# A change to a kernel

A Trainium2 kernel in raw Bass. Each change is traced through the code before it is run; then its result is given, and at the end why.

## The inputs

From the reference program:

~~~python
kernel_name = 'mk_vit_tower_d2_tok_img1024_r4_b74220'
~~~

The reference program's inputs, by name, type and shape:

~~~text
x: float32 [16, 3, 96, 96]
L0_tok_W1: float32 [768, 256]
L0_tok_b1: float32 [256]
L0_tok_W2: float32 [256, 256]
L0_tok_b2: float32 [256]
L0_attn_qkv_w: float32 [256, 768]
L0_attn_qkv_b: float32 [768]
L0_attn_out_w: float32 [256, 256]
L0_attn_out_b: float32 [256]
L0_attn_w1: float32 [256, 1024]
L0_attn_b1: float32 [1024]
L0_attn_w2: float32 [1024, 256]
L0_attn_b2: float32 [256]
L0_attn_g1: float32 [256]
L0_attn_be1: float32 [256]
L0_attn_g2: float32 [256]
L0_attn_be2: float32 [256]
L0_ffn_shared_up: float32 [2, 128, 256]
L0_ffn_shared_down: float32 [2, 256, 128]
L0_ffn_routed_up: float32 [16, 128, 256]
L0_ffn_routed_down: float32 [16, 256, 128]
L0_ffn_router_w: float32 [16, 256]
L1_attn_Wq: float32 [256, 256]
L1_attn_bq: float32 [256]
L1_attn_Wk: float32 [256, 256]
L1_attn_bk: float32 [256]
L1_attn_Wv: float32 [256, 256]
L1_attn_bv: float32 [256]
L1_attn_Wo: float32 [256, 256]
L1_attn_bo: float32 [256]
L1_ffn_in_proj_w: float32 [4, 768, 256]
L1_ffn_in_proj_b: float32 [4, 768]
L1_ffn_out_proj_w: float32 [4, 256, 256]
L1_ffn_out_proj_b: float32 [4, 256]
L1_ffn_ln1_w: float32 [4, 256]
L1_ffn_ln1_b: float32 [4, 256]
L1_ffn_lin1_w: float32 [4, 1024, 256]
L1_ffn_lin1_b: float32 [4, 1024]
L1_ffn_lin2_w: float32 [4, 256, 1024]
L1_ffn_lin2_b: float32 [4, 256]
L1_ffn_ln2_w: float32 [4, 256]
L1_ffn_ln2_b: float32 [4, 256]
L1_ffn_gate_w: float32 [4, 256]
L1_ffn_gate_b: float32 [4]
~~~

## The kernel

This version passes the check below. Parts that the changes do not touch are left out, as marked.

~~~python
from collections import Counter
from contextlib import ExitStack
import numpy as np
import concourse.bass as bass
from concourse import mybir
F32 = mybir.dt.float32
F32R = mybir.dt.float32r
ALU = mybir.AluOpType
ACT = mybir.ActivationFunctionType
AX = mybir.AxisListType
P = 128
D = 256
C = D // P
IMAGES = 16
TOK = 36
HALVES = 2
HI = IMAGES // HALVES
NT = HI * TOK
HD = 16
HC = P // HD
PATCH = 768
KP = PATCH // P
FF = 1024
ROUTED, SHARED, TOPK = 16, 2, 4
EXPERTS, TOP2 = 4, 2
LN_EPS = 1e-5
ATTN_EPS = 1e-6
GROUPS = [(0, 3), (3, 3), (6, 2)]
SLOTS = 3
PITCH = SLOTS * TOK
MARGIN = (SLOTS - 1) * TOK
PADDED = MARGIN + HI * PITCH
TILE = 512
RING = 5
STAGES = 2
RT = 96
RB = NT // RT
UB = 4
WB = 4
HID = 8
def bias_columns():
    names = [("tok_b1", 2), ("tok_b2", 2), ("l0_qk_b", 4), ("l0_out_b", 2), ("l0_b1", 8), ("l0_b2", 2),
             ("g1", 2), ("be1", 2), ("g2", 2), ("be2", 2), ("l1_out_b", 2)]
    for e in range(EXPERTS):
        names += [(f"e{e}_qk_b", 4), (f"e{e}_out_b", 2), (f"e{e}_b1", 8), (f"e{e}_b2", 2),
                  (f"e{e}_g1", 2), (f"e{e}_be1", 2), (f"e{e}_g2", 2), (f"e{e}_be2", 2)]
    at, out = 0, {}
    for name, n in names:
        out[name] = (at, n)
        at += n
    return out, at
TOK_TILES = (PATCH + D) * D // (P * TILE)
ATT_ALONE = 4 * D * D // (P * TILE)
BLOCK_TILES = ATT_ALONE + 2 * D * FF // (P * TILE)
MOE_TILES = SHARED + ROUTED
ATT_TILES = [TOK_TILES] + [TOK_TILES + BLOCK_TILES + MOE_TILES + ATT_ALONE + e * BLOCK_TILES for e in range(EXPERTS)]
K_MEAN = 0
K_BLOCK = K_MEAN + P
K_DELTA = K_BLOCK + PITCH
K_IDENT = K_DELTA + TOK
K_FIRST = K_IDENT + P
K_EYE8 = K_FIRST + RB * ROUTED
K_ONES = K_EYE8 + HI
K_SHAPE = K_ONES + P
def shape_constants():
    k = np.zeros((P, K_SHAPE), np.float32)
    k[:, K_MEAN:K_MEAN + P] = 1.0 / D
    r = np.arange(PITCH)
    k[:PITCH, K_BLOCK:K_BLOCK + PITCH] = r[:, None] // TOK == r[None] // TOK
    k[:PITCH, K_DELTA:K_DELTA + TOK] = r[:, None] % TOK == np.arange(TOK)[None]
    k[:, K_IDENT:K_IDENT + P] = np.eye(P)
    k[:, K_FIRST:K_FIRST + RB * ROUTED] = np.arange(RB * ROUTED) % ROUTED != 0
    k[:HI, K_EYE8:K_EYE8 + HI] = np.eye(HI)
    k[:, K_ONES:K_ONES + P] = 1.0
    return k
def build_tower(nc, patches, weights, biases, vbias, hbias, router, gate, gate_b, constants, out, mixed):
    bcol, nbias = bias_columns()
    tiles = weights.shape[1] // TILE
    with ExitStack() as ctx:
        def sb(name, shape, dt=F32):
            return ctx.enter_context(nc.sbuf_tensor(name, shape, dt))
        def sem(name):
            return ctx.enter_context(nc.semaphore(name))
        u_ring = [ctx.enter_context(nc.psum_tensor(f"u_ring{i}", [P, TILE], F32)) for i in range(UB)]
        w_ring = [ctx.enter_context(nc.psum_tensor(f"w_ring{i}", [P, TILE], F32)) for i in range(WB)]
# ... lines 86 to 99 left out
        xr = sb("xr", [P, HALVES, C, NT])
# ... lines 101 to 132 left out
        with nc.sbuf_tensor("gb", [P, 2, NT], F32) as gb, \
                nc.sbuf_tensor("gth", [ROUTED, HALVES, NT], F32R) as gth, \
                nc.sbuf_tensor("gtl", [ROUTED, HALVES, NT], F32R) as gtl:
            pass
        qks = sb("qks", [P, C, 3, NT], F32R)
        with nc.sbuf_tensor("patch_raw", [P, HALVES, KP, NT], F32) as patch_raw, \
                nc.sbuf_tensor("patch_h", [P, HALVES, KP, NT], F32R) as patch_h, \
                nc.sbuf_tensor("patch_l", [P, HALVES, KP, NT], F32R) as patch_l:
            pass
        with nc.sbuf_tensor("head_products", [PITCH, 2, HD ** 3], F32) as head_products:
            pass
        qkx = sb("qkx", [P, HC, C, 3, NT], F32R)
        with nc.sbuf_tensor("av", [P, C, HC, NT], F32) as av:
# ... lines 146 to 156 left out
        patch_split = sem("patch_split")
        u_full, u_taken = sem("u_full"), sem("u_taken")
        d_full, d_taken = sem("d_full"), sem("d_taken")
        a_split = sem("a_split")
        norm_in = sem("norm_in")
# ... lines 162 to 188 left out
        flat = "p h c n -> p (h c n)"
        hb = xr[:].rearrange(flat)[:, 0:3 * D]
        hq = t2[0:PITCH].rearrange(flat)[:, 0:4 * D]
        hp = av[0:PITCH].rearrange("p c s n -> p (c s n)")[:, 0:HD ** 3]
        hv_p = head_products
        units = [(hv, g) for hv in range(HALVES) for g in range(len(GROUPS))]
        cube = [HD, HD, HD]
        SHARE = 6
        def value_products(u, heads):
            m, na = GROUPS[units[u][1]][1] * TOK, heads.stop - heads.start
            val = hq[0:m, D * (2 + u % 2):D * (3 + u % 2)].rearrange("p (b d) -> p d b", d=HD)
            shape = [m, na, HD, HD]
            return (hv_p[0:m, u % 2].rearrange("p (a d b) -> p a d b", a=HD, b=HD)[:, heads],
                    (h_s(u).rearrange("p (a b) -> p a b", b=HD)[:, heads].unsqueeze(2).to_broadcast(shape),
                     val.unsqueeze(1).to_broadcast(shape)))
        def h_s(u):
            return e_t[0:GROUPS[units[u][1]][1] * TOK, u % 2, 0:D]
        block = ctx.enter_context(nc.Block())
        def bc(name, i):
            return bias[:, bcol[name][0] + i:bcol[name][0] + i + 1]
        class Tally:
            def __init__(self, eng):
                self.eng, self.n = eng, Counter()
            def up(self, s, by=1):
                self.n[s.name] += by
                return s, by
            def more(self, s, by=1):
                self.n[s.name] += by
                self.eng.wait_ge(s, self.n[s.name])
            def own(self, s):
                self.eng.wait_ge(s, self.n[s.name])
            def room(self, s, used, size):
                if used >= size:
                    self.eng.wait_ge(s, used - size + 1)
        steps = [(hv, c, g) for hv in range(HALVES) for c in range(C) for g in range(len(GROUPS))]
        J, G = len(steps), len(GROUPS)
        ROUNDS = range(-2, J + 1)
        STAGE = {G - 3 + G * c: c for c in range(C)}
        PREPARE = {G - 2 + G * c: c for c in range(C)}
        N2_VAR = -1
        GATE_LOGITS = -2
        OUT_P = 2 * J // 3 + 1
        N1_VAR = OUT_P + 2
        FF_TILES = [("up", 0), ("up", 1), ("down", 0), ("up", 2), ("down", 1), ("down", 2), ("up", 3), ("down", 3)]
        LEAD, BETWEEN = 5, 3
        FF_REST = ([(1, i) for i in range(LEAD)]
                   + [(hv, i) for i in range(LEAD, len(FF_TILES)) for hv in range(HALVES)])
        FF_ORDER = [(0, i) for i in range(LEAD)] + FF_REST
        LATE = 2 * sum(way == "up" for way, _ in FF_TILES[BETWEEN:LEAD])
        made = [(hv, FF_TILES[i][1]) for hv, i in FF_ORDER if FF_TILES[i][0] == "up"]
        eaten = [(hv, FF_TILES[i][1]) for hv, i in FF_ORDER if FF_TILES[i][0] == "down"]
        aided = {blk: [i for i in range(ATT_TILES[blk] + ATT_ALONE + RING, ATT_TILES[blk] + BLOCK_TILES + RING - 1)
                       if i < tiles] for blk in range(1 + EXPERTS)}
        MOE_AHEAD, moe_tile = RING - 2, ATT_TILES[0] + BLOCK_TILES
        moe_aided = {e: moe_tile + e + MOE_AHEAD for e in range(1, MOE_TILES)}
        all_aided = list(range(STAGES)) + [i for blk in aided for i in aided[blk]] + list(moe_aided.values())
        EARLY = range(2, 1 + EXPERTS)
        def u_rounds(softmax, before, base):
            u, out = base + 2 * C, {}
            for j in ROUNDS:
                if 0 <= j + 1 < J:
                    u += 1
                    out["scores", steps[j + 1][:2]] = u
                u += softmax and 0 <= j < J
                if 0 <= j - 1 < J:
                    hv, c, g = steps[j - 1]
                    u += GROUPS[g][1]
                    out[hv, c] = u
                u += 2 * (j in STAGE) + HALVES * (before and j == N2_VAR) + (j == N1_VAR)
            return out, u + 2
        norm_u, ff_u = HALVES, HALVES * FF // P
        av_full = []
        banks_u = HALVES * C + 2 * norm_u
        for blk in range(1 + EXPERTS):
            products_at, banks_u = u_rounds(blk > 0, blk > 1, banks_u)
            av_full.append(products_at)
            banks_u += ff_u
            if blk == 0:
                banks_u += norm_u + HALVES * (SHARED + 2 * ROUTED) + 2 * norm_u
        @block.gpsimd
        def _(pool):
            def load(i):
                pool.dma_start(stage[:, i % STAGES], weights[:, TILE * i:TILE * (i + 1)]
                               ).then_inc(stage_dma[i % STAGES], 16)
            t = Tally(pool)
            def expand_v(c):
                for s in range(SLOTS):
                    r = slice(TOK * s, TOK * (s + 1))
                    g = sum(ni > s for _, ni in GROUPS)
                    to, come = (ap[:, 0:g].bitcast(F32).rearrange("p g (l d) -> p (g l) d", l=2)[:, :, P * c:P * (c + 1)]
                                for ap in (vm[r, s], vs[r]))
                    pool.dma_start(to, come).then_inc(v_dma[c], 16)
# ... lines 281 to 286 left out
            for i in range(tiles):
                if i == ATT_TILES[0] + 3:
                    pool.wait_ge(u_full, HALVES * C)
                    nc.gpsimd.memset(qkx[:].bitcast(F32), 0.0).then_inc(zeroed, 1)
                if i == ATT_TILES[1] - ATT_ALONE + RING:
# ... lines 292 to 304 left out
                if i in first_tile:
                    blk, part = first_tile[i]
                    if part == 0:
# ... lines 308 to 310 left out
                        t.more(v_split)
                        pool.wait_ge(u_taken, av_full[blk][0, 0])
                        expand_v(0)
                    else:
                        pool.wait_ge(u_taken, av_full[blk][0, 1])
                        expand_v(1)
                raw = stage[:, i % STAGES]
# ... lines 318 to 325 left out
                nc.gpsimd.tensor_tensor(wl[:, i % RING], raw, wh[:, i % RING].bitcast(F32),
                                        ALU.subtract).then_inc(w_ready, 1 + (i in all_aided))
                if i + STAGES < tiles and i + STAGES not in all_aided:
                    pool.wait_ge(w_ready, 2 * (i + 1))
                    load(i + STAGES)
        @block.sync
        def _(sp):
# ... lines 333 to 341 left out
            for n in range(1 + EXPERTS):
# ... lines 343 to 357 left out
                def extract(blk, hv, c):
                    sp.wait_ge(u_taken, av_full[blk][hv, c])
                    for s in range(HC):
                        r = slice(HD * s, HD * (s + 1))
                        sp.dma_start(t1[r, hv, c], av[r, c, s]).then_inc(av_dma[hv][c], 16)
                if n == 1:
                    sp.wait_ge(zeroed, 4)
                def expand(c, scored=None):
                    t.more(qk_split)
                    if scored:
                        sp.wait_ge(u_taken, scored)
                    for s in range(HC):
                        r = slice(HD * s, HD * (s + 1))
                        sp.dma_start(qkx[r, s, c].bitcast(F32), qks[r, c].bitcast(F32)).then_inc(qk_dma[c], 16)
# ... lines 372 to 393 left out
        def _(pe):
            t = Tally(pe)
            n = Counter()
            def u_bank():
                t.room(u_taken, n["u"], UB)
                n["u"] += 1
                return u_ring[(n["u"] - 1) % UB]
            def d_bank():
                t.room(d_taken, n["d"], WB)
                n["d"] += 1
                return w_ring[(n["d"] - 1) % WB]
            def product(o, lhs, rhs, start, stop):
                first = nc.tensor.matmul(o, lhs[0], rhs[0], start=start, stop=False)
                second = nc.tensor.matmul(o, lhs[0], rhs[1], start=False, stop=False)
                if n["tiles_done"]:
                    first.then_inc(w_used, n["tiles_done"])
                    n["tiles_done"] = 0
                if n["hid_done"]:
                    second.then_inc(hid_used, n["hid_done"])
                    n["hid_done"] = 0
                return nc.tensor.matmul(o, lhs[1], rhs[0], start=False, stop=stop)
            def tile(i):
                pe.wait_ge(w_ready, 2 * (n["tile"] + i + 1))
                return (n["tile"] + i) % RING
            def done(k):
                n["tile"] += k
                n["tiles_done"] += k
            def w(s, col, width=P):
                return wh[:, s, col:col + width], wl[:, s, col:col + width]
            def a(hv, k, cols=slice(0, NT)):
                return ah[:, hv, k, cols], al[:, hv, k, cols]
            def feature_mean(o, src, full):
                for k in range(C):
                    last = nc.tensor.matmul(o[:, 0:NT], kshape[:, K_MEAN:K_MEAN + P], src[:, k],
                                            start=(k == 0), stop=(k == C - 1))
                last.then_inc(full, 1)
            def mean(src, hv, added=None):
                if added:
                    pe.wait_ge(d_taken, added)
                else:
                    t.more(norm_in)
                feature_mean(d_bank(), src[:, hv], d_full)
            def variance(hv):
                t.more(squared)
                feature_mean(u_bank(), t2[:, hv], u_full)
            def norms(src, residual):
                ends = [n["d"] - C * (HALVES - 1 - hv) if residual else None for hv in range(HALVES)]
                for hv in range(HALVES):
                    mean(src, hv, ends[hv])
                for hv in range(HALVES):
                    variance(hv)
            def linear2(hv, s, bank, full):
                for m in range(2):
                    o = bank()[:, 0:NT]
                    for k in range(C):
                        last = product(o, w(s, P * (2 * m + k)), a(hv, k), k == 0, k == C - 1)
                    last.then_inc(full, 1)
                return last
            def prepare(hv, c, with_v=True, with_qk=True, ahead=0):
                if with_qk:
                    if c == 0:
                        t.more(a_split)
                    for i in range(2):
                        s, o = tile(ahead + i), u_bank()[:, 0:NT]
                        for k in range(C):
                            last = product(o, w(s, P * (C * c + k)), a(hv, k), k == 0, k == C - 1)
                        last.then_inc(u_full, 1)
                if c == 0 and with_v:
                    s = tile(2)
                    for i0, ni in GROUPS:
                        o = d_bank()[0:ni * TOK, 0:D]
                        for k in range(C):
                            last = product(o, a(hv, k, slice(TOK * i0, TOK * (i0 + ni))),
                                           w(s, D * k, D), k == 0, k == C - 1)
                        last.then_inc(d_full, 1)
            def image_logits():
                t.more(xm_ready)
                for hv in range(HALVES):
                    o = d_bank()[0:HI, 0:EXPERTS]
                    for k in range(C):
                        last = nc.tensor.matmul(o, xm[:, hv, k], gt[:, EXPERTS * k:EXPERTS * (k + 1)],
                                                start=(k == 0), stop=(k == C - 1))
                    last.then_inc(d_full, 1)
            def spread_gates():
                t.more(wx_ready)
                for hv in range(HALVES):
                    nc.tensor.matmul(d_bank()[:, 0:EXPERTS * HI], kshape[0:HI, K_ONES:K_ONES + P],
                                     wx[:, hv].rearrange("i e j -> i (e j)"), start=True, stop=True).then_inc(d_full, 1)
            def attention(blk):
                softmax, before = blk > 0, blk > 1
                first, xr_before = n["tile"], n["d"]
                scores = {}
                def out_proj(hv):
                    t.more(a_split)
                    n["tile"] = first + 3
                    linear2(hv, tile(0), d_bank, d_full)
                    n["tile"] = first
                    return n["d"]
                def images(step):
                    hv, c, g = step
                    i0, ni = GROUPS[g]
                    for i in range(ni):
                        at = PITCH * (i0 + i) + MARGIN - TOK * i
                        yield (slice(at, at + ni * TOK), slice(TOK * (i0 + i), TOK * (i0 + i + 1)),
                               i == 0, i == ni - 1)
                for c in range(C):
                    prepare(0, c, with_qk=c > 0 or blk not in EARLY)
                if before:
                    for hv in range(HALVES):
                        mean(xr, hv, xr_before - C * (HALVES - 1 - hv))
                for j in ROUNDS:
                    if j + 2 < J:
                        hv, c, g = steps[j + 2]
                        r = slice(0, GROUPS[g][1] * TOK)
                        if g == 0 and softmax:
                            t.more(pads_ready)
                            t.more(qk_dma[c], 16 * HC)
                        if softmax:
                            o = d_bank()[r, 0:HC * TOK]
                            for padded, own, start, stop in images(steps[j + 2]):
                                last = nc.tensor.matmul(o, qpad[:, c, padded], qkx[:, :, c, 2, own], start=start, stop=stop)
                            last.then_inc(d_full, 1)
                    if 0 <= j + 1 < J:
                        hv, c, g = steps[j + 1]
                        r = slice(0, GROUPS[g][1] * TOK)
                        if g == 0 and not softmax:
                            t.more(pads_ready)
                            t.more(qk_dma[c], 16 * HC)
                        o = u_bank()[r, 0:HC * TOK]
                        for padded, own, start, stop in images(steps[j + 1]):
                            last = product(o, (kpad[:, 0, c, padded], kpad[:, 1, c, padded]),
                                           (qkx[:, :, c, 0, own], qkx[:, :, c, 1, own]), start, stop and not softmax)
                        if softmax:
                            t.more(mx_ready)
                            last = nc.tensor.matmul(o, block_w[r, r], mx[r, (j + 1) % 2], start=False, stop=True)
                        last.then_inc(u_full, 1)
                        scores[j + 1] = n["u"]
                    if 0 <= j < J:
                        r = slice(0, GROUPS[steps[j][2]][1] * TOK)
                        pe.wait_ge(u_taken, scores[j])
                        o = (u_bank() if softmax else d_bank())[r, 0:HC * TOK]
                        nc.tensor.matmul(o, kshape[r, K_BLOCK:K_BLOCK + r.stop], e_t[r, j % 2], start=True, stop=True
                                         ).then_inc(u_full if softmax else d_full, 1)
                    if 0 <= j - 1 < J:
                        hv, c, g = steps[j - 1]
# ... lines 539 to 543 left out
                        for i in range(ni):
                            o = u_bank()[:, 0:HC * TOK]
                            product(o, (vm[r, i, g, P * c:P * (c + 1)], vm[r, i, g, D + P * c:D + P * (c + 1)]),
                                    (eh[r, (j - 1) % 3], el[r, (j - 1) % 3]), True, True
                                    ).then_inc(u_full, 1)
                    if j in STAGE:
                        prepare(1, STAGE[j], with_v=False)
                    if j in PREPARE:
                        prepare(1, PREPARE[j], with_qk=False)
                        if PREPARE[j] == C - 1:
                            n["tiles_done"] += 3
                    if before and j == N2_VAR:
                        for hv in range(HALVES):
                            variance(hv)
                    if blk == 1 and j == GATE_LOGITS:
                        image_logits()
                    if blk == 1 and j == GATE_LOGITS + 2:
                        spread_gates()
                    if j == OUT_P:
                        residual = out_proj(0)
                    if j == OUT_P + 1:
                        mean(xr, 0, residual)
                    if j == N1_VAR:
                        variance(0)
# ... lines 568 to 577 left out
                ff(0, 2)
                pe.wait_ge(d_taken, residual)
                feature_mean(u_bank(), xr[:, 1], u_full)
                if LEAD > BETWEEN:
                    ff(0, BETWEEN)
# ... lines 583 to 587 left out
                for hv, i in FF_REST:
                    if (hv, i) == (0, len(FF_TILES) - 1) and blk + 1 in EARLY:
                        prepare(0, 0, with_v=False, ahead=len(FF_TILES))
                    ff(hv, i)
                end()
            def feed_forward():
                acc, before = {}, t.n[hid_ready.name]
                slots = {pair: 2 * k for k, pair in enumerate(made)}
                def fold(hv):
                    acc[hv] = [d_bank() for _ in range(C)]
                def tile_products(hv, i):
                    way, p = FF_TILES[i]
                    s = tile(i)
                    if way == "up":
                        linear2(hv, s, u_bank, u_full)
                    else:
                        for b in range(2):
                            block = slots[hv, p] + b
                            pe.wait_ge(hid_ready, before + block + 1)
                            for m in range(C):
                                last = product(acc[hv][m][:, 0:NT], w(s, P * (2 * b + m)),
                                               (hid[:, block % HID, 0], hid[:, block % HID, 1]),
                                               p == 0 and b == 0, p == len(FF_TILES) // 2 - 1 and b == 1)
                                if p == len(FF_TILES) // 2 - 1 and b == 1:
                                    last.then_inc(d_full, 1)
# ... lines 613 to 615 left out
                def end():
                    n["tile"] += len(FF_TILES)
                    n["hid"] += 2 * len(made)
                    t.up(hid_ready, 2 * len(made))
                return tile_products, fold, end
            def back(u):
                if u >= 0:
                    m = GROUPS[units[u][1]][1] * TOK
                    t.more(back_dma[u % 2], 16)
                    for c in range(C):
                        nc.tensor.transpose(d_bank()[:, 0:m], rs[0:m, u % 2, P * c:P * (c + 1)],
                                            kshape[0:m, K_IDENT:K_IDENT + m]).then_inc(d_full, 1)
            for hv in range(HALVES):
                t.more(patch_split)
                for m in range(C):
                    o = u_bank()[:, 0:NT]
                    for k in range(KP):
                        b = KP * m + k
                        s = tile(b // 4)
                        last = product(o, w(s, P * (b % 4)), (patch_h[:, hv, k], patch_l[:, hv, k]),
                                       k == 0, k == KP - 1)
                    last.then_inc(u_full, 1)
            done(3)
            s = tile(0)
            pe.wait_ge(k_ready, 1)
            for hv in range(HALVES):
                t.more(a_split)
# ... lines 643 to 667 left out
            E = SHARED + ROUTED
            for e in range(E + 1):
                if e < E:
                    s = tile(1 if e else 0)
                    for hv in range(HALVES):
                        o = u_bank()[:, 0:NT]
                        for k in range(C):
                            last = product(o, w(s, P * k), a(hv, k), k == 0, k == C - 1)
                        last.then_inc(u_full, 1)
                        if e >= SHARED:
                            if e == SHARED and hv == 0:
                                pe.wait_ge(d_taken, gates)
                            r = e - SHARED
                            o = u_bank()[:, 0:NT]
                            pick = eye_w[:, r:r + 1].to_broadcast([ROUTED, P])
                            nc.tensor.matmul(o, pick, gth[:, hv], start=True, stop=False)
                            nc.tensor.matmul(o, pick, gtl[:, hv], start=False, stop=True
                                             ).then_inc(u_full, 1)
                if e:
                    s = tile(0)
# ... lines 688 to 697 left out
                    done(1)
            norms(h, True)
            t.more(a_split, HALVES)
            for u in range(len(units) + 3):
# ... lines 702 to 717 left out
            done(1)
            norms(h, True)
            for e in range(EXPERTS):
                attention(1 + e)
            norms(xr, True)
        @block.scalar
        def _(act):
            t = Tally(act)
            n = Counter()
            def bank():
                t.more(u_full)
                n["u"] += 1
                return u_ring[(n["u"] - 1) % UB]
            def rsqrt(hv):
                o = bank()[:, 0:NT]
                nc.scalar.activation(rstd[:, hv], o, ACT.Ln, bias=eps_t[:, 0:1]).then_inc(*t.up(u_taken))
                t.own(u_taken)
                nc.scalar.activation(rstd[:, hv], rstd[:, hv], ACT.Exp, scale=-0.5).then_inc(*t.up(r_ready))
            def squares(hv, mean_taken=d_taken, _one=1):
                t.more(dve_in)
                for c, s in enumerate((mean_taken, squared)):
                    nc.scalar.activation(t2[:, hv, c], t1[:, hv, c], ACT.Square).then_inc(s, 1)
            def affine(hv, g, b):
                t.more(dve_in)
                for c in range(C):
                    last = nc.scalar.activation(ah[:, hv, c], t2[:, hv, c], ACT.Identity,
                                                scale=bc(g, c), bias=bc(b, c))
                last.then_inc(*t.up(act_out))
            def norms(g=None, b=None):
                for hv in range(HALVES):
                    squares(hv)
                for hv in range(HALVES):
                    rsqrt(hv)
                if g:
                    for hv in range(HALVES):
                        affine(hv, g, b)
            def round_tile(i):
                t.more(aid_dma[i % STAGES], 16)
                if i >= RING:
                    act.wait_ge(w_used, i - RING + 1)
                nc.scalar.activation(wh[:, i % RING], stage[:, i % STAGES], ACT.Copy).then_inc(w_high, 1)
            def attention(blk, qk_bias, norm1, before, f, b1):
                softmax = blk > 0
                def prepare(hv, c, qk_bias=qk_bias):
                    for i, dst in ((0, t1), (1, t2)):
                        o = bank()[:, 0:NT]
                        nc.scalar.activation(dst[:, hv, c], o, ACT.Identity, bias=bc(qk_bias, 2 * i + c)
                                             ).then_inc(*t.up(u_taken))
                    if not softmax:
                        for _m in range(2):
                            t.more(dve_in)
                            nc.scalar.activation(xr[:, hv, c], xr[:, hv, c], ACT.Exp).then_inc(*t.up(act_out))
                for c in range(C):
                    if c or blk not in EARLY:
                        prepare(0, c)
                if blk in EARLY:
                    round_tile(aided[blk - 1][-1])
                for j in ROUNDS:
                    if j == N1_VAR:
                        squares(0)
                    if 0 <= j + 1 < J:
                        r = slice(0, GROUPS[steps[j + 1][2]][1] * TOK)
                        o = bank()[r, 0:HC * TOK]
                        t.room(ps_ready, n["e"], 2)
                        n["e"] += 1
                        score_f, sc = (ACT.Exp, HD ** -0.5) if softmax else (ACT.Identity, 1.0)
                        nc.scalar.activation(e_t[r, (j + 1) % 2], o, score_f, scale=sc).then_inc(*t.up(u_taken))
                    if softmax and 0 <= j < J:
                        r = slice(0, GROUPS[steps[j][2]][1] * TOK)
                        o = bank()[r, 0:HC * TOK]
                        nc.scalar.activation(rs[r, j % 2], o, ACT.Ln).then_inc(*t.up(u_taken))
                        t.own(u_taken)
                        nc.scalar.activation(rs[r, j % 2], rs[r, j % 2], ACT.Exp, scale=-1.0
                                             ).then_inc(*t.up(r_ready))
                    if 0 <= j - 1 < J:
                        hv, c, g = steps[j - 1]
                        i0, ni = GROUPS[g]
                        if g == 0:
                            if n["av", c]:
                                act.wait_ge(av_dma[1 - hv][c], 16 * HC * ((n["av", c] + 1) // 2))
                            n["av", c] += 1
                        for i in range(ni):
                            o = bank()[:, 0:HC * TOK].rearrange("p (s q) -> p s q", q=TOK)
                            at = TOK * (i0 + i)
                            nc.scalar.activation(av[:, c, :, at:at + TOK], o, ACT.Copy
                                                 ).then_inc(*t.up(u_taken))
                    if before and j == N2_VAR - 1:
                        for hv in range(HALVES):
                            squares(hv)
                    if blk == 1 and j == GATE_LOGITS + 1:
                        for hv in range(HALVES):
                            t.more(dve_in)
                            nc.scalar.activation(ge[:, hv], gl[:, hv], ACT.Exp).then_inc(*t.up(act_out))
                    if j in STAGE:
                        prepare(1, STAGE[j])
                    if before and j == N2_VAR:
                        for hv in range(HALVES):
                            rsqrt(hv)
                    if j == N1_VAR:
                        rsqrt(0)
                affine(0, *norm1)
                todo = [bc(b1, 2 * p + m) for _, p in made for m in range(2)]
                def hiddens(k):
                    for _ in range(k):
                        hidden(f, todo.pop(0))
                hiddens(4)
                n["u"] += 1
                t.up(u_full)
                squares(1, *t.up(u_taken))
                hiddens(LATE)
                if not softmax:
                    nc.scalar.preload_act_table_set("natural_log_exp_and_others")
                rsqrt(1)
                affine(1, *norm1)
                high = [i for i in aided[blk]]
                for blocks_first, free in ((4, 1), (2, 2), (2, 1), (2, 1)):
                    hiddens(blocks_first)
                    for i in high[:free]:
                        round_tile(i)
                    high = high[free:]
                if blk + 1 in EARLY:
                    prepare(0, 0, f"e{blk}_qk_b")
                for i in high[:-1] if blk + 1 in EARLY else high:
                    round_tile(i)
            def hidden(f, b):
                o = bank()[:, 0:NT]
                t.room(hid_ready, n["hf"], 2)
                nc.scalar.activation(hf[:, n["hf"] % 2], o, f, **({"bias": b} if b is not None else {})
                                     ).then_inc(*t.up(u_taken))
                n["hf"] += 1
            for i in range(STAGES):
                round_tile(i)
            act.wait_ge(k_ready, 1)
            for hv in range(HALVES):
                for m in range(C):
                    o = bank()[:, 0:NT]
                    nc.scalar.activation(t1[:, hv, m], o, ACT.Silu, bias=bc("tok_b1", m)).then_inc(*t.up(u_taken))
            nc.scalar.preload_act_table_set("natural_log_exp_and_others")
            norms()
            norms("g1", "be1")
            attention(0, "l0_qk_b", ("g2", "be2"), False, ACT.Gelu, "l0_b1")
            nc.scalar.preload_act_table_set("natural_log_exp_and_others")
            norms()
# ... lines 861 to 863 left out
            for e in range(SHARED + ROUTED):
                for hv in range(HALVES):
                    hidden(ACT.Gelu, None)
                    if e >= SHARED:
                        o = bank()[:, 0:NT]
                        nc.scalar.activation(gb[:, n["gb"] % 2], o, ACT.Copy).then_inc(*t.up(u_taken))
                        n["gb"] += 1
                if e in moe_aided:
# ... lines 872 to 882 left out
        def _(dve):
# ... lines 884 to 886 left out
            def step(ins):
                ins.then_inc(*t.up(dve_step))
                t.own(dve_step)
            def tell(ins, s):
                ins.then_inc(*t.up(s))
                t.own(s)
            def banks(k=1):
                n["u"] += k
            def taken():
                n["u"] += 1
                dve.wait_ge(u_taken, n["u"])
            def bank():
                t.more(d_full)
                n["d"] += 1
                return w_ring[(n["d"] - 1) % WB]
            def take(ins):
                ins.then_inc(*t.up(d_taken))
                t.own(d_taken)
            def split(src, hv):
                step(v.tensor_copy(ah[:, hv], src))
                tell(v.tensor_tensor(al[:, hv], src, ah[:, hv].bitcast(F32), ALU.subtract), a_split)
            def affine(dst, hv, g, b):
                for c in range(C):
                    step(v.tensor_scalar(dst[:, hv, c], t2[:, hv, c], bc(g, c), bc(b, c), ALU.mult, ALU.add))
            def low(src, hv, g, b):
                affine(src, hv, g, b)
                t.more(act_out)
                tell(v.tensor_tensor(al[:, hv], src[:, hv], ah[:, hv].bitcast(F32), ALU.subtract), a_split)
            def center(src, hv, from_u=False):
                if from_u:
                    n["u"] += 1
                    dve.wait_ge(u_full, n["u"])
                    o = u_ring[(n["u"] - 1) % UB][:, 0:NT]
                else:
                    o = bank()[:, 0:NT]
                    t.up(d_taken)
                tell(v.tensor_tensor(t1[:, hv], src[:, hv], o.unsqueeze(1).to_broadcast([P, C, NT]), ALU.subtract),
                     dve_in)
            def normal(dst, hv, s=None):
                t.more(r_ready)
                ins = v.tensor_tensor(dst[:, hv], t1[:, hv], rstd[:, hv].unsqueeze(1).to_broadcast([P, C, NT]), ALU.mult)
                if s is not None:
                    tell(ins, s)
                else:
                    step(ins)
            def norms(src, dst, g=None, b=None, last=False, then=None):
                for hv in range(HALVES):
                    center(src, hv)
                banks(HALVES)
                for hv in range(HALVES):
                    normal(t2 if g else dst, hv, then if last or not g else dve_in)
                if g:
                    for hv in range(HALVES):
                        (affine if last else low)(dst, hv, g, b)
            def residual(dst, src, b, halves=range(HALVES)):
                for hv in halves:
                    for c in range(C):
                        o = bank()[:, 0:NT]
                        if b:
                            take(v.scalar_tensor_tensor(dst[:, hv, c], o, bc(b, c), src[:, hv, c], ALU.add, ALU.add))
                        else:
                            take(v.tensor_tensor(dst[:, hv, c], o, src[:, hv, c], ALU.add))
            def gated(e, hv):
                for c in range(C):
                    step(v.tensor_tensor(by_image(rstd[:])[:, c], by_image(xr[:, hv])[:, c],
                                         wimg[:, hv, e].unsqueeze(2).to_broadcast([P, HI, TOK]), ALU.mult))
                last = v.tensor_tensor(h[:, hv], h[:, hv], rstd[:], ALU.add)
                if e == EXPERTS - 1:
                    tell(last, out_ready)
                else:
                    step(last)
            def images(ap):
                return ap[:, :, MARGIN:PADDED].rearrange("p c (i w) -> p c i w", w=PITCH)[:, :, :, 0:TOK]
            def by_image(ap):
                return ap.rearrange("p c (i q) -> p c i q", q=TOK)
            def image_gates(stage):
                for hv in range(HALVES):
                    if stage == 0:
                        step(v.tensor_reduce(xm[:, hv], by_image(x[:, hv]), AX.X, ALU.add))
                        ins = v.tensor_scalar(xm[:, hv], xm[:, hv], 1.0 / TOK, None, ALU.mult)
                        if hv:
                            tell(ins, xm_ready)
                        else:
                            step(ins)
                    if stage == 1:
                        step(v.memset(lg1[:, hv], -3e38))
                        take(v.tensor_tensor(lg1[:, hv, 0:EXPERTS], bank()[0:HI, 0:EXPERTS], gtb[0:HI], ALU.add))
                        step(v.max(top1[:, hv], lg1[:, hv]))
                        tell(v.tensor_scalar(gl[:, hv], lg1[:, hv, 0:EXPERTS], top1[:, hv, 0:1], None, ALU.subtract),
                             dve_in)
                    if stage == 2:
                        t.more(act_out)
                        ex, total = ge[:, hv], sel_n[0:HI, 0:1]
                        step(v.tensor_reduce(total, ex, AX.X, ALU.add))
                        step(v.reciprocal(total, total))
                        step(v.tensor_scalar(ex, ex, total, None, ALU.mult))
                        keep = select(lg1[:, hv, 0:EXPERTS], top1[:, hv:hv + 1, TOP2 - 1:TOP2],
                                      kshape[0:HI, K_FIRST:K_FIRST + EXPERTS], TOP2, HI, 1, EXPERTS,
                                      sm[0:HI, 0:2 * EXPERTS].rearrange("p (a n) -> p a n", a=2))
                        step(v.tensor_tensor(keep, keep, ex, ALU.mult))
                        ins = v.tensor_tensor(wx[:, hv], keep.unsqueeze(2).to_broadcast([HI, EXPERTS, HI]),
                                              kshape[0:HI, K_EYE8:K_EYE8 + HI].unsqueeze(1)
                                              .to_broadcast([HI, EXPERTS, HI]), ALU.mult)
                        if hv:
                            tell(ins, wx_ready)
                        else:
                            step(ins)
                    if stage == 3:
                        o = bank()[:, 0:EXPERTS * HI].rearrange("p (e i) -> p e i", i=HI)
                        take(v.tensor_copy(wimg[:, hv], o))
            def attention(softmax, src, blk, res, out_b, norm_dst, norm1):
                before = blk > 1
                def prepare(hv, c, with_v=True, with_qk=True):
                    if with_qk:
                        stage_qk(hv, c)
                        pad_qk(hv, c)
                    if with_v and c == 0:
                        prepare_v(hv)
                def stage_qk(hv, c):
                    banks(2)
                    dve.wait_ge(u_taken, n["u"])
                    q, k, ex = t1[:, hv, c], t2[:, hv, c], xr[:, hv, c]
                    if not softmax:
                        for m in (q, k):
                            tell(v.tensor_scalar(ex, m, 0.0, None, ALU.min), dve_in)
# ... lines 1012 to 1015 left out
                    n["att", c] += 1
                    step(v.tensor_copy(qks[:, c, 0], q))
                    step(v.tensor_copy(qks[:, c, 2], k))
                    tell(v.tensor_tensor(qks[:, c, 1], q, qks[:, c, 0].bitcast(F32), ALU.subtract), qk_split)
                def pad_qk(hv, c):
                    q, k = t1[:, hv, c], t2[:, hv, c]
                    row = lambda ap: ap.rearrange("p (i q) -> p i q", q=TOK)
                    v.tensor_copy(images(kpad[:, 0])[:, c], row(k))
                    ins = v.tensor_tensor(images(kpad[:, 1])[:, c], row(k), row(qks[:, c, 2].bitcast(F32)), ALU.subtract)
                    if softmax:
                        ins = v.tensor_copy(images(qpad)[:, c], row(q))
                    tell(ins, pads_ready)
                def prepare_v(hv):
                    dve.wait_ge(vb_dma, 16 * (blk + 1))
                    for d in range(C):
                        if n["vs"]:
                            dve.wait_ge(v_dma[d], 16 * SLOTS * n["vs"])
                    n["vs"] += 1
                    for g, (i0, ni) in enumerate(GROUPS):
                        r = slice(0, ni * TOK)
                        o = bank()[r, 0:D]
                        take(v.tensor_tensor(vf[r], o, vb[r, blk % 2], ALU.add))
                        step(v.tensor_copy(vs[r, g, 0:D], vf[r]))
                        last = v.tensor_tensor(vs[r, g, D:2 * D], vf[r], vs[r, g, 0:D].bitcast(F32), ALU.subtract)
                        if g < len(GROUPS) - 1:
                            step(last)
                    tell(last, v_split)
                def own_products(hv):
                    for c in range(C):
                        t.more(av_dma[hv][c], 16 * HC)
                    split(t1[:, hv], hv)
                if softmax and blk not in EARLY:
                    split(src[:, 0], 0)
                for c in range(C):
                    prepare(0, c, with_qk=c > 0 or blk not in EARLY)
                for j in ROUNDS:
                    if blk == 1 and 0 <= j - GATE_LOGITS < 4:
                        image_gates(j - GATE_LOGITS)
                    if before and j == N2_VAR - 1:
                        for hv in range(HALVES):
                            center(xr, hv)
                    if before and j == N2_VAR + 1:
                        for hv in range(HALVES):
                            normal(t2, hv)
                            affine(xr, hv, f"e{blk - 2}_g2", f"e{blk - 2}_be2")
                    if before and j == N2_VAR + 2:
                        for hv in range(HALVES):
                            gated(blk - 2, hv)
                    if j == OUT_P:
                        own_products(0)
                    if j == OUT_P + 1:
                        residual(xr, res, out_b, [0])
                    if j == N1_VAR:
                        center(xr, 0)
                    if j == N1_VAR + 1:
                        normal(t2, 0, dve_in)
                    if softmax and j + 2 < J:
                        m = GROUPS[steps[j + 2][2]][1] * TOK
                        lim = shift[0:m, j % 2]
                        o = bank()[0:m, 0:HC * TOK].rearrange("p (s k) -> p s k", k=TOK)
                        v.tensor_reduce(lim, o, AX.X, ALU.max, negate=True).then_inc(*t.up(d_taken))
                    banks(0 <= j + 1 < J)
                    scores_u = n["u"]
                    if 0 <= j < J:
                        r = slice(0, GROUPS[steps[j][2]][1] * TOK)
                        i = j % 2
                        if softmax:
                            banks()
                            t.more(r_ready)
                        else:
                            o = bank()[r, 0:HC * TOK]
                            take(v.tensor_scalar(rs[r, i], o, ATTN_EPS, None, ALU.max))
                            step(v.reciprocal(rs[r, i], rs[r, i]))
                        v.tensor_tensor(e_t[r, i], e_t[r, i], rs[r, i], ALU.mult).then_inc(*t.up(dve_step))
                    if softmax and j + 2 < J:
                        t.own(d_taken)
                        v.tensor_tensor(mx[0:m, j % 2],
                                        kshape[0:m, K_DELTA:K_DELTA + TOK].unsqueeze(1).to_broadcast([m, HC, TOK]),
# ... lines 1094 to 1101 left out
                    if j in STAGE:
                        if softmax and STAGE[j] == 0:
                            split(src[:, 1], 1)
                        stage_qk(1, STAGE[j])
                    if j in PREPARE:
                        dve.wait_ge(u_taken, scores_u)
                        pad_qk(1, PREPARE[j])
                        prepare(1, PREPARE[j], with_qk=False)
                    if before and j == N2_VAR:
                        banks(HALVES)
                    if j == N1_VAR:
# ... lines 1113 to 1115 left out
                def hiddens(k):
                    for _ in range(k):
                        b = next(blocks)
                        used = first - 1 if b < HID else first + 2 * eaten.index(made[(b - HID) // 2]) + b % 2
                        hidden(False, b % HID, used)
                dve.wait_ge(av_dma[1][0], t.n[av_dma[1][0].name] + 16 * HC)
                hiddens(4)
                own_products(1)
                residual(xr, res, out_b, [1])
                center(xr, 1, from_u=True)
                hiddens(LATE)
                banks()
                normal(t2, 1, dve_in)
                low(norm_dst, 1, *norm1)
                hiddens(2 * len(made) - 6 - LATE)
                if blk + 1 in EARLY:
                    split(src[:, 0], 0)
                hiddens(2)
                if blk + 1 in EARLY:
                    prepare(0, 0, with_v=False)
            def hidden(by_gate, slot=None, used=None):
                taken()
# ... lines 1138 to 1200 left out
            def heads_back(u):
                if u >= 0:
                    hv, g = units[u]
                    i0, ni = GROUPS[g]
                    for c in range(C):
                        take(v.tensor_copy(t1[:, hv, c, TOK * i0:TOK * (i0 + ni)], bank()[:, 0:ni * TOK]))
            def split_patches(hv):
                dve.wait_ge(patch_dma[hv], 16)
                step(v.tensor_copy(patch_h[:, hv], patch_raw[:, hv]))
                tell(v.tensor_tensor(patch_l[:, hv], patch_raw[:, hv], patch_h[:, hv].bitcast(F32), ALU.subtract),
                     patch_split)
# ... lines 1212 to 1220 left out
            for hv in range(HALVES):
                banks(C)
                dve.wait_ge(u_taken, n["u"])
                split(t1[:, hv], hv)
            for hv in range(HALVES):
# ... lines 1226 to 1284 left out
def blocks(w, order):
    k, m = w.shape[0] // P, w.shape[1] // P
    b = w.reshape(k, P, m, P)
    return b.transpose((1, 2, 0, 3) if order == "mk" else (1, 0, 2, 3)).reshape(P, -1)
def expert_pairs(w1, w2):
    a, b = blocks(w1, "mk"), blocks(w2, "km")
    order = [(a, 0), (a, 1), (b, 0), (a, 2), (b, 1), (b, 2), (a, 3), (b, 3)]
    return [m[:, TILE * p:TILE * (p + 1)] for m, p in order]
def attention_weights(wq, wk, wv, wo):
    return [blocks(wq, "mk"), blocks(wk, "mk"), blocks(wv, "km"), blocks(wo, "mk")]
def kernel(**inputs):
# ... lines 1296 to 1306 left out
    for up, down in zip(ups, downs):
# ... lines 1308 to 1340 left out
    args = [nc.dram_tensor(k, v.shape, mybir.dt.from_np(v.dtype), kind="ExternalInput").ap()
            for k, v in arrays.items()]
    out = nc.dram_tensor("out", (HALVES, P, C, NT), F32, kind="ExternalOutput").ap()
    mixed = nc.dram_tensor("mixed", (IMAGES, HD, TOK, HD), F32, kind="Internal").ap()
# ... lines 1345 to 1348 left out
def blocks_narrow(w):
    return w.reshape(C, P, -1).transpose(1, 0, 2).reshape(P, -1)
~~~

## The check

Each version is built for the chip and then run in the instruction-level simulator with its race detector on. The run must end, and the outputs must be finite and agree with the reference within bounds. A version can fail by a data race, a semaphore race, a deadlock, NaN or inf, wrong values, a read of memory that it has not written, or a refusal by the build. The simulator fills memory that was never written with NaN and refuses most reads of bytes that still belong to an earlier tile.

## Change 1, to the kernel above

~~~diff
--- before.py
+++ after.py
@@ -225,7 +225,7 @@
         ROUNDS = range(-2, J + 1)
         STAGE = {G - 3 + G * c: c for c in range(C)}
         PREPARE = {G - 2 + G * c: c for c in range(C)}
-        N2_VAR = -1
+        N2_VAR = -2
         GATE_LOGITS = -2
         OUT_P = 2 * J // 3 + 1
         N1_VAR = OUT_P + 2
@@ -244,7 +244,7 @@
         all_aided = list(range(STAGES)) + [i for blk in aided for i in aided[blk]] + list(moe_aided.values())
         EARLY = range(2, 1 + EXPERTS)
         def u_rounds(softmax, before, base):
-            u, out = base + 2 * C, {}
+            u, out = base + 2 * C + HALVES * before, {}
             for j in ROUNDS:
                 if 0 <= j + 1 < J:
                     u += 1
@@ -496,11 +496,15 @@
                         at = PITCH * (i0 + i) + MARGIN - TOK * i
                         yield (slice(at, at + ni * TOK), slice(TOK * (i0 + i), TOK * (i0 + i + 1)),
                                i == 0, i == ni - 1)
-                for c in range(C):
-                    prepare(0, c, with_qk=c > 0 or blk not in EARLY)
+                if blk not in EARLY:
+                    prepare(0, 0)
+                prepare(0, 1)
                 if before:
                     for hv in range(HALVES):
-                        mean(xr, hv, xr_before - C * (HALVES - 1 - hv))
+                        pe.wait_ge(d_taken, xr_before - C * (HALVES - 1 - hv))
+                        feature_mean(u_bank(), xr[:, hv], u_full)
+                if blk in EARLY:
+                    prepare(0, 0, with_qk=False)
                 for j in ROUNDS:
                     if j + 2 < J:
                         hv, c, g = steps[j + 2]
@@ -770,6 +774,11 @@
                 for c in range(C):
                     if c or blk not in EARLY:
                         prepare(0, c)
+                if before:
+                    for hv in range(HALVES):
+                        n["u"] += 1
+                        t.up(u_full)
+                        squares(hv, *t.up(u_taken))
                 if blk in EARLY:
                     round_tile(aided[blk - 1][-1])
                 for j in ROUNDS:
@@ -801,9 +810,6 @@
                             at = TOK * (i0 + i)
                             nc.scalar.activation(av[:, c, :, at:at + TOK], o, ACT.Copy
                                                  ).then_inc(*t.up(u_taken))
-                    if before and j == N2_VAR - 1:
-                        for hv in range(HALVES):
-                            squares(hv)
                     if blk == 1 and j == GATE_LOGITS + 1:
                         for hv in range(HALVES):
                             t.more(dve_in)
@@ -1046,14 +1052,17 @@
                     split(t1[:, hv], hv)
                 if softmax and blk not in EARLY:
                     split(src[:, 0], 0)
-                for c in range(C):
-                    prepare(0, c, with_qk=c > 0 or blk not in EARLY)
+                if blk not in EARLY:
+                    prepare(0, 0)
+                prepare(0, 1)
+                if before:
+                    for hv in range(HALVES):
+                        center(xr, hv, from_u=True)
+                if blk in EARLY:
+                    prepare(0, 0, with_qk=False)
                 for j in ROUNDS:
                     if blk == 1 and 0 <= j - GATE_LOGITS < 4:
                         image_gates(j - GATE_LOGITS)
-                    if before and j == N2_VAR - 1:
-                        for hv in range(HALVES):
-                            center(xr, hv)
                     if before and j == N2_VAR + 1:
                         for hv in range(HALVES):
                             normal(t2, hv)
~~~

### Trace

1. The hunks, in order.
- `N2_VAR` goes from -1 to -2, moving the variance, `normal`/`affine` and `gated` rounds.
- `u_rounds` starts `HALVES * before` higher; this feeds `av_full` and the "scores" waits on `u_taken`.
- PE: `prepare(0, 1)` first, then two means of `xr` into `u_ring` instead of `w_ring`, then the V product for early blocks.
- ACT: two `squares` before `round_tile`, each releasing one `u_taken`; the old ones in the rounds go, with their `d_taken` increments.
- DVE: `prepare(0, 1)`, two `center(..., from_u=True)`, then V; the old centers in round -2 go.

2. Constants. `G` is 3, `J` is 12, `ROUNDS` is -2..12, `STAGE` is {0:0, 3:1}, `PREPARE` is {1:0, 4:1}, `OUT_P` is 9 and `N1_VAR` is 11. `EARLY` is 2, 3, 4, and `before` is `blk > 1`, so both name the same blocks. For blocks 0 and 1 the code reduces to `prepare(0, 0)`, `prepare(0, 1)`, and `u_rounds` adds 0. Those blocks are unaffected.

3. Does the u-bank count agree on all engines? Let an early block's base be B, the count before its own QK(0,0). PE takes B+1, B+2 for QK(0,0) near the end of the previous block. That call comes before `ff(0, 7)`, after every "up" tile, since the last up is index 6. Then B+3, B+4 go to QK(0,1), B+5, B+6 to the means, B+7, B+8 to the variances in round -2, and B+9 to the first score in round -1.
DVE: `banks(2)` at the end of the previous block, `banks(2)` in `prepare(0, 1)`, then `n["u"] += 1` per center gives B+5, B+6. `banks(HALVES)` at round -2 gives B+8, and `banks(0 <= j + 1 < J)` at -1 gives B+9.
ACT: four `bank()` calls, two manual `n["u"] += 1` with `t.up(u_full)`, and two `rsqrt` calls.
`u_rounds`: B + 4 + 2, then +2 at j=-2, then the first score at B+9. All four agree, and the carried `banks_u` includes the two means.

4. Is a mean bank released before DVE has read it? `center` waits `dve.wait_ge(u_full, n["u"])`, reads `u_ring`, and `tell(..., dve_in)` fires on completion. ACT does `t.more(dve_in)` before the first Square, whose `then_inc(s, 1)` has `s` = `u_taken`. PE reuses the bank only through `t.room(u_taken, n["u"], UB)`. Mean B+5 needs `u_taken` at B+1, and score B+9 needs B+5. ACT is strict FIFO by the Trainium skill's TensorE page, and its printed `u_taken` increments follow bank order. The PSUM page raises an error for two engines on one bank and quadrant; here the accesses to each bank are chained by these waits.

5. Does the ring W still count correctly? PE no longer takes two d banks for the means. DVE's `from_u` arm skips `bank()` and `t.up(d_taken)`, and ACT's `squares` gives `u_taken` in place of `d_taken`. Each of the three loses two. The next d bank is V on PE, and `prepare_v` calls `bank()` next on DVE. The order matches.

6. Is `xr` complete when PE reads it? The new line `pe.wait_ge(d_taken, xr_before - C * (HALVES - 1 - hv))` waits for `xr_before - 2` and then `xr_before`. `xr_before = n["d"]` is taken before any bank of this block, and no V bank can have added a release yet, since V now follows on PE. The waits therefore count only the previous block's takes. The lines with the feed-forward residual are left out, but `take` releases after the write of `dst`.

7. Does `center` overwrite a live `t1`? It writes `t1[:, 0]` and `t1[:, 1]`, and `t1[:, 0]` held q of both c. `stage_qk` copied q into `qks`, ending in `tell(..., qk_split)`; `pad_qk` then read q and k, and `tell(ins, pads_ready)` waits for its last instruction. The c=0 part did this at the end of the previous block. The DMA expansion reads `qks`, not `t1`. For half 1 the last user is `normal(t2, 1, dve_in)`, earlier on DVE with its own wait. The writes come after all reads.

8. And `t2`? The Squares write `t2[:, 0]`, which held k. The last reader is `pad_qk` on DVE, completed before `center` raises `dve_in`. ACT's own prepare writes to t1 and t2 precede, and DVE waited `u_taken` for them. `t2[:, 1]` was read by `low` on DVE and by ACT's `affine(1)`, both earlier in the same chains. Closed by `t.more(dve_in)`.

9. Does the `dve_in` tally stay paired? The sequence is: the previous block's `normal(t2, 1, dve_in)` with ACT's `affine(1)`, then the two centers with the two `squares`, then `center(xr, 0)` near round 11. Softmax blocks do not take the printed `not softmax` uses. `squared` still rises once per half, and PE's `variance` takes them in round -2.

10. Is there a cycle of waits? PE: QK(0,1), means, V, score d bank, variances. ACT: takes QK, squares, `round_tile`, rsqrt, first exponential. DVE: stage and pad, centers, V, max reduction of round -2, `normal` in round -1. The centers need only means; the squares need only centers; V needs neither the squares nor this `round_tile`. The variances need `squared`, already raised before `round_tile`. `normal` needs `r_ready`, after rsqrt on ACT.
The tile in `round_tile` is `ATT_TILES[blk] + 3`: `ATT_TILES[blk-1] + 12 + 5 - 2`. Its wait is `w_used >= ATT_TILES[blk] - 1`, and PE's pending `tiles_done` is carried by the first product, now QK(0,1), which precedes the means. V needs tile 2, not 3. Nothing loops back on the printed lines. The loading lines for aided tiles are partly left out.

11. The earlier rounds. `normal` at -1 reads `t1` for both halves; round 0's ACT `prepare(1, 0)` overwrites `t1[:, 1, 0]` only after PE's product, which waits `a_split` from DVE's `split(src[:, 1], 1)`, later than `normal` on DVE. `normal` overwrites `t2` after `r_ready`, which implies the variance matmul ended. `affine` writes `xr` after the means were read (the `u_full` wait). `gated` at round 0 uses `rstd` as scratch after both normals, and the next `rsqrt` is at round 11. `r_ready` order is two rsqrts, then the softmax reciprocals from round 0, the same on ACT and DVE.

12. DMA consumers. `extract` and the printed `expand_v` calls wait on `av_full`, which step 3 found exact, so `extract` does not overwrite `t1` before DVE's earlier `normal`. `vs` is guarded by `v_dma`, and `v_split` merely comes later. The out projection's `a_split` count does not change.

13. Weighing. No printed access lacks an order, and no count disagrees. The riskiest new access is DVE reading the mean from `u_ring` while ACT does the releasing; it closes with `t.more(dve_in)` ahead of the Square that increments `u_taken`, together with `HALVES * before` in `u_rounds`. The operands (fp32 matmul to PSUM, one PSUM input on DVE) are legal. The forecast is a pass, with the residue of risk in the left-out lines.

Verdict before the run: it passes the check (chance of passing: 88 in 100).

### Result

The version passed the check.

## Why change 1 passed

A near version failed with a semaphore race:

~~~text
SemaphoreRace: DVE (I-9325) increments semaphore 116:d_taken from 116 to 117 and is not ordered after PE (I-3679)'s wait for it >= 115, which can be met by Activation (I-6810) (incremented it to 115) and also by this update: on hardware the wait may pass after either.
~~~

From that version to this one:

~~~diff
--- before.py
+++ after.py
@@ -245,5 +245,5 @@
         EARLY = range(2, 1 + EXPERTS)
         def u_rounds(softmax, before, base):
-            u, out = base + 2 * C, {}
+            u, out = base + 2 * C + HALVES * before, {}
             for j in ROUNDS:
                 if 0 <= j + 1 < J:
@@ -502,5 +502,6 @@
                 if before:
                     for hv in range(HALVES):
-                        mean(xr, hv, xr_before - C * (HALVES - 1 - hv))
+                        pe.wait_ge(d_taken, xr_before - C * (HALVES - 1 - hv))
+                        feature_mean(u_bank(), xr[:, hv], u_full)
                 if blk in EARLY:
                     prepare(0, 0, with_qk=False)
@@ -776,5 +777,7 @@
                 if before:
                     for hv in range(HALVES):
-                        squares(hv)
+                        n["u"] += 1
+                        t.up(u_full)
+                        squares(hv, *t.up(u_taken))
                 if blk in EARLY:
                     round_tile(aided[blk - 1][-1])
@@ -1055,5 +1058,5 @@
                 if before:
                     for hv in range(HALVES):
-                        center(xr, hv)
+                        center(xr, hv, from_u=True)
                 if blk in EARLY:
                     prepare(0, 0, with_qk=False)
~~~

The place most likely to break is the release count of the W ring. In the near version the two means used `d_bank()`, ahead of the three V banks. `squares(hv)` released them on ACT through its default `mean_taken=d_taken`, while `prepare_v` releases V banks on DVE through `take`.

The message's numbers fit (pairing likely): the means are banks 115 and 116, the V banks 117 to 119. The third V bank has 118 used before it, so `t.room(d_taken, n["d"], WB)` waits for 118 - 4 + 1 = 115. That is mean 0's release by ACT, but DVE's take of the first V bank could supply it too, and nothing orders that take after PE's wait or after ACT's release.

Now `feature_mean(u_bank(), xr[:, hv], u_full)` and `squares(hv, *t.up(u_taken))` move these releases to `u_taken`, which every printed increment raises on ACT. By the same count the V banks become 115 to 117 and wait for 111 to 113, below the 114 PE has already waited for in `pe.wait_ge(d_taken, xr_before - ...)`. `HALVES * before` keeps the `av_full` counts exact.

The rule, from the message: a wait must not be satisfiable by an increment that it did not count and that is ordered neither after it nor after the increments it counted. In the original kernel V preceded the means; a mean's release was first needed in round 0, likely protected by PE's `t.more(squared)` in `variance` in round -1.

On a chip. No chip run of this version is shown, and a pass in the simulator leaves that open.

The trace in hindsight. The forecast was right. Steps 3 and 5 carry it: bank counts agree on all engines, and the means leave `d_taken` for `u_taken`. Step 5 checks that each side "loses two" and that the order of banks matches; it does not ask which engine could meet a `d_taken` wait for a V bank, which is where the near version failed. Step 4 names ACT as the printed raiser of `u_taken`, and step 6 shows PE waiting for `xr_before` before V, so the needed facts are present but not joined. Steps 6 and 10 lean on left-out lines for the feed-forward residual and the aided-tile loads; the pass settles those doubts for the simulator only.

To carry over. When a change reorders banks in a ring whose release semaphore two engines increment, compute each reuse wait's value and check that an uncounted increment from the other engine, ordered neither after the wait nor after the increments it counts, cannot meet it.
